# A change to a kernel

A Trainium2 kernel in raw Bass for eight cores. Each change is traced through the code before it is run; then its result is given, and at the end why.

## The inputs

From the reference program:

~~~python
kernel_name = 'mk_seq_postln_d1_jaxref_1024_330853'
def setup_inputs(seed: int = 0):
    np.random.seed(seed)
    _w = jnp.asarray
    def _L0_attn_setup():
        import jax, jax.numpy as jnp
        import numpy as np
        B, N, D_MODEL, H = (4, 2048, 1024, 16)
        key = jax.random.key(seed)
        k1, k2, k3 = jax.random.split(key, 3)
        x = jax.random.normal(k1, (B, N, D_MODEL), dtype=jnp.float32)
        Wqkv = jax.random.normal(k2, (3 * D_MODEL, D_MODEL), dtype=jnp.float32) * 0.02
        bqkv = jnp.zeros((3 * D_MODEL,), dtype=jnp.float32)
        Wo = jax.random.normal(k3, (D_MODEL, D_MODEL), dtype=jnp.float32) * 0.02
        bo = jnp.zeros((D_MODEL,), dtype=jnp.float32)
        return {'x': x, 'Wqkv': Wqkv, 'bqkv': bqkv, 'Wo': Wo, 'bo': bo}
    _L0_attn_in = _L0_attn_setup()
    def _L0_ffn_setup():
        import jax, jax.numpy as jnp
        import numpy as np
        H = 1024
        DFF = 4096
        E_ROUTED = 7
        TOP_K = 2
        def _swiglu(flat, gate_w, up_w, down_w):
            g = flat @ gate_w.T
            up = flat @ up_w.T
            return jax.nn.silu(g) * up @ down_w.T
        key = jax.random.key(seed)
        ks = jax.random.split(key, 8)
        s = 0.02
        return {'x': jax.random.normal(ks[0], (4, 2048, H), jnp.float32), 'shared_up': jax.random.normal(ks[1], (DFF, H), jnp.float32) * s, 'shared_gate': jax.random.normal(ks[2], (DFF, H), jnp.float32) * s, 'shared_down': jax.random.normal(ks[3], (H, DFF), jnp.float32) * s, 'routed_up': jax.random.normal(ks[4], (E_ROUTED, DFF, H), jnp.float32) * s, 'routed_gate': jax.random.normal(ks[5], (E_ROUTED, DFF, H), jnp.float32) * s, 'routed_down': jax.random.normal(ks[6], (E_ROUTED, H, DFF), jnp.float32) * s, 'router_w': jax.random.normal(ks[7], (E_ROUTED, H), jnp.float32) * 0.02}
    _L0_ffn_in = _L0_ffn_setup()
    _d = {
        "L0_attn_x": _L0_attn_in["x"],
        "L0_attn_Wqkv": _L0_attn_in["Wqkv"],
        "L0_attn_bqkv": _L0_attn_in["bqkv"],
        "L0_attn_Wo": _L0_attn_in["Wo"],
        "L0_attn_bo": _L0_attn_in["bo"],
        "L0_ffn_shared_up": _L0_ffn_in["shared_up"],
        "L0_ffn_shared_gate": _L0_ffn_in["shared_gate"],
        "L0_ffn_shared_down": _L0_ffn_in["shared_down"],
        "L0_ffn_routed_up": _L0_ffn_in["routed_up"],
        "L0_ffn_routed_gate": _L0_ffn_in["routed_gate"],
        "L0_ffn_routed_down": _L0_ffn_in["routed_down"],
        "L0_ffn_router_w": _L0_ffn_in["router_w"],
    }
    _x0 = _d["L0_attn_x"]
    _d["L0_attn_x"] = jax.random.normal(jax.random.fold_in(jax.random.key(seed), 1), (4, 4096, 1024), dtype=_x0.dtype)
    del _x0
    return _d
~~~

## The kernel

This version passes the check below. Parts that the changes do not touch are left out, as marked.

~~~python
import numpy as np
import concourse.bass as bass
import concourse.mybir as mybir
from concourse.bass_utils import run_bass_kernel_spmd
F32 = mybir.dt.float32
BF16 = mybir.dt.bfloat16
I32 = mybir.dt.int32
AF = mybir.ActivationFunctionType
ALU = mybir.AluOpType
AX = mybir.AxisListType
B, N, D = 4, 4096, 1024
DFF, NEXP = 4096, 7
TOK = 2048
KC = 8
PAIRS = 8
KT = 32
QCN, QW = 4, 512
NT = 16
FQN = 8
FA = 6
TCN = 4
TILES = (2 * TOK + NEXP * 255) // 256
NCH = 16
CHF = 256
ROW = 3 * KC * CHF
RING = 8
X1N = 12
BLK = 2 * TILES
PIN = (5, 10, 15)
NP = len(PIN)
FREE = [c for c in range(NCH) if c not in PIN]
STREAM = 5
def ring_slot(k):
    t, c = k // NCH, k % NCH
    return STREAM + PIN.index(c) if c in PIN else (t * len(FREE) + FREE.index(c)) % STREAM
def ring_fill(k):
    t, c = k // NCH, k % NCH
    return 16 * (t + 1) if c in PIN else 16 * ((t * len(FREE) + FREE.index(c)) // STREAM + 1)
ITER = PAIRS * QCN * KT
ESN = 4
CONVN = 3
CONV_A = 10
CONV_B = 6 * CONV_A + 8
MAIN = [(kind, c) for c in range(8) for kind in (("V", "K", "Q") if c < 4 else ("V", "K"))]
KQ = [m for m in MAIN if m[0] != "V"]
GROUPS = []
# ... lines 47 to 51 left out
NG = len(GROUPS)
PARTS = [(j, part) for j in range(NG) for part in range(1 if GROUPS[j][0] == "B" else 4)]
def parts_before(i):
    return min(len(PARTS), i * len(PARTS) // (QCN * KT - 10))
def build_nc():
    nc = bass.Bass("TRN2", target_bir_lowering=False)
    xt_in = nc.dram_tensor("xt_in", [128, 8, KC, 512], F32, kind="ExternalInput").ap()
    xq = nc.dram_tensor("xq", [TOK, D], F32, kind="ExternalInput").ap()
    wqkv_t = nc.dram_tensor("wqkv_t", [128, PAIRS, 3, KC, 128], F32, kind="ExternalInput").ap()
    wo_t = nc.dram_tensor("wo_t", [128, KC * D], F32, kind="ExternalInput").ap()
    bq_c = nc.dram_tensor("bq_c", [128, 8], F32, kind="ExternalInput").ap()
    bk_c = nc.dram_tensor("bk_c", [128, 8], F32, kind="ExternalInput").ap()
    bo_row = nc.dram_tensor("bo_row", [1, D], F32, kind="ExternalInput").ap()
    bv_row = nc.dram_tensor("bv_row", [1, D], F32, kind="ExternalInput").ap()
    ident32 = nc.dram_tensor("ident32", [128, 128], F32, kind="ExternalInput").ap()
    upper = nc.dram_tensor("upper", [128, 128], F32, kind="ExternalInput").ap()
    grid = nc.dram_tensor("grid", [128, 80], F32, kind="ExternalInput").ap()
    sgt = nc.dram_tensor("sgt", [128, KC, DFF], F32, kind="ExternalInput").ap()
    sut = nc.dram_tensor("sut", [128, KC, DFF], F32, kind="ExternalInput").ap()
    sdt = nc.dram_tensor("sdt", [128, 32, D], F32, kind="ExternalInput").ap()
    wtab = nc.dram_tensor("wtab", [NEXP * NCH * 128, ROW], F32, kind="ExternalInput").ap()
    rw_t = nc.dram_tensor("rw_t", [128, KC, 7], F32, kind="ExternalInput").ap()
    out = nc.dram_tensor("out", [TOK, D], F32, kind="ExternalOutput").ap()
    wbf = nc.dram_tensor("wbf", [NEXP * len(FREE) * 128, ROW], BF16, kind="Internal").ap()
    x1d = nc.dram_tensor("x1d", [TOK, D], BF16, kind="Internal").ap()
    slot_d = nc.dram_tensor("slot_d", [128 * BLK, 1], I32, kind="Internal").ap()
    x1td = nc.dram_tensor("x1td", [128, KC, TOK], BF16, kind="Internal").ap()
    ybuf = nc.dram_tensor("ybuf", [TILES * 256, D], F32, kind="Internal").ap()
    al = nc.alloc_sbuf_tensor
# ... lines 81 to 90 left out
    eps_s = al("eps_s", [128, 1], F32)
    bob_s = al("bob_s", [128, D], F32)
    bst = al("bst", [128, 2, 12], F32)
    mv = al("mv", [128, NT, 2], F32)
    lnv = al("lnv", [128, NT], F32)
    rstd = al("rstd", [128, NT], F32)
    nmean = al("nmean", [128, NT], F32)
    shift = al("shift", [128, NT], F32)
    vecs = al("vecs", [128, 12, NT], F32)
    tok_i = al("tok_i", [128, NT], I32)
    zero_i = al("zero_i", [128, BLK], I32)
    slot_i = al("slot_i", [128, 2, NT], I32)
# ... lines 103 to 111 left out
    nc.sbuf_base = (nc.sbuf_base + 63) // 64 * 64
# ... lines 113 to 116 left out
    nc.sbuf_base = r0
# ... lines 118 to 123 left out
    nc.sbuf_base = y0
    hbuf = al("hbuf", [128, 2, 4, 512], BF16)
    s1b = al("s1b", [128, 4, 512], BF16)
    nc.sbuf_base = r0
# ... lines 128 to 140 left out
    nc.sbuf_base = r0 + 32768
    acc = al("acc", [128, NT, D], F32)
    assert nc.sbuf_base == r0_end
    a0 = r0_end
    nc.sbuf_base = a0
# ... lines 146 to 153 left out
    nc.sbuf_base = b0 + 24576
# ... lines 155 to 159 left out
    nc.sbuf_base = a0
    ring = [al(f"ring{i}", [128, ROW], BF16) for i in range(RING)]
    nc.sbuf_base = a0
    slot_base = [a0 + 2 * ROW * i for i in range(RING)]
    nc.sbuf_base = slot_base[5]
# ... lines 165 to 167 left out
    nc.sbuf_base = slot_base[0]
    wg2.append(al("wg21", [128, KC, 512], BF16))
    nc.sbuf_base = slot_base[7]
    wu2.append(al("wu21", [128, KC, 512], BF16))
    nc.sbuf_base = y0 + 8192
    wd2.append(al("wd21", [128, 4, D], BF16))
    x1T2, spare = [], []
    for tc, i in enumerate((1, 2, 3, 4)):
        nc.sbuf_base = slot_base[i]
# ... lines 177 to 180 left out
        nc.sbuf_base = spare[i]
        outb.append(al(f"outb{i}", [128, D], F32))
    nc.sbuf_base = spare[2]
    s1e = al("s1e", [128, 4, 512], BF16)
    nc.sbuf_base = r0
    yg = al("yg", [128, 2, 2, D], F32)
    assert nc.sbuf_base <= y0
    nc.sbuf_base = b0
    avs = al("avs", [128, 2, QW], F32)
    rcp = al("rcp", [128, QW], F32)
    K_p = al("K_p", [128, 2, N], BF16)
    V_p = al("V_p", [128, 2, KT, 192], BF16)
    q_p = al("q_p", [128, 2, TOK], BF16)
    wqkv_s = al("wqkv_s", [128, 2, 3, KC, 128], BF16)
# ... lines 195 to 199 left out
    pb = [nc.alloc_psum_tensor(f"pb{i}", [128, 512], F32) for i in range(8)]
    nc.psum_base = pz
    pbh = [nc.alloc_psum_tensor(f"pbh{i}", [128, 1024], BF16) for i in range(8)]
    nc.psum_base = pz
    ps = [nc.alloc_psum_tensor(f"ps{i}", [128, 1024], F32) for i in range(2)]
# ... lines 205 to 207 left out
    sem = nc.alloc_semaphore
# ... lines 209 to 211 left out
    wqkv_in = [sem("wqkv_in0"), sem("wqkv_in1")]
    proj_done, proj_copied, sq_set, mx_set = sem("proj_done"), sem("proj_copied"), sem("sq_set"), sem("mx_set")
    mx_step, ln_step, nm_set = sem("mx_step"), sem("ln_step"), sem("nm_set")
    s_done, exp_done, av_done = sem("s_done"), sem("exp_done"), sem("av_done")
    avs_set, rcp_set, attn_set = sem("avs_set"), sem("rcp_set"), sem("attn_set")
# ... lines 217 to 231 left out
    yt_done, yv_set, ya_set = sem("yt_done"), sem("yv_set"), sem("ya_set")
    y_out = [sem("y_out0"), sem("y_out1")]
    pin_step = sem("pin_step")
    yg_in = [sem(f"yg_in{i}") for i in range(2)]
    x1td_out = sem("x1td_out")
    x1T2_in = [sem(f"x1T2_in{i}") for i in range(TCN)]
    wg2_in, wu2_in, wd2_in = ([sem(f"{n}{i}") for i in range(2)] for n in ("wg2_in", "wu2_in", "wd2_in"))
    f_set, fst_set, fbn_set, fln_set, frs_set, fo_set = (
        sem("f_set"), sem("fst_set"), sem("fbn_set"), sem("fln_set"), sem("frs_set"), sem("fo_set"))
    store_out = [sem(f"store_out{i}") for i in range(2)]
    SH_UNITS = FQN * TCN
    UA = FA * TCN
    SA = UA * 4
    NCK = TILES * NCH
    def shared_step(i):
        return i if i < SA else i + 17 * TILES
    def shared_silu(i):
        return i + 1 if i < SA else i + 1 + NCK
    def chunk_step(k):
        t, c = k // NCH, k % NCH
        return SA + 1 + 17 * t + c + (1 if c == NCH - 1 and t < TILES - 1 else 0)
    def gather_step(t):
        return SA if t == 0 else SA + 17 * t - 1
    def tensor_program(t):
        def project(hp, j, part):
            kind, c = GROUPS[j]
            n = hp * NG + j
            bank = pb[6 + n % 2]
            if part == 0:
                if n >= 2:
                    t.wait_ge(proj_copied, n - 1)
                if kind == "B":
                    t.wait_ge(sq_set, hp * 12 + c + 1)
                else:
                    t.wait_ge(x_in[c], 16)
            if kind == "B":
                mm = t.matmul(bank[:], ones_m[:], sq[:, c % 4, :], start=True, stop=True)
            elif kind == "V":
                for kc in range(KC):
                    mm = t.matmul(bank[:, part * 128:(part + 1) * 128], xT[:, c, kc, part * 128:(part + 1) * 128],
                                  wqkv_s[:, hp % 2, 2, kc, :], start=(kc == 0), stop=(kc == KC - 1))
            else:
                for kc in (2 * part, 2 * part + 1):
                    mm = t.matmul(bank[:], wqkv_s[:, hp % 2, 1 if kind == "K" else 0, kc, :], xT[:, c, kc, :],
                                  start=(kc == 0), stop=(kc == KC - 1))
            if kind == "B" or part == 3:
                mm.then_inc(proj_done, 1)
        t.wait_ge(const_set, 1)
        t.wait_ge(wqkv_in[0], 16)
        for j, part in PARTS:
            project(0, j, part)
        for it in range(ITER + 2):
            hp, qc, kt = it // (QCN * KT), it // KT % QCN, it % KT
            if it < ITER:
                if qc == 0 and kt == 0:
                    t.wait_ge(proj_copied, NG * (hp + 1))
                if it >= 2:
                    t.wait_ge(exp_done, it - 1)
                for h2 in range(2):
                    hs = slice(h2 * 64, h2 * 64 + 64)
                    t.matmul(ps[it % 2][:, h2 * 512:(h2 + 1) * 512], K_p[hs, hp % 2, kt * 128:(kt + 1) * 128],
                             q_p[hs, hp % 2, qc * 512:(qc + 1) * 512],
                             start=True, stop=True).then_inc(s_done, 1)
            if it >= 2:
                ia = it - 2
                ka, pa = ia % KT, ia // (QCN * KT) % 2
                t.wait_ge(exp_done, ia + 1)
                if ka == 0 and ia > 0:
                    t.wait_ge(avs_set, 2 * (ia // KT))
                t.matmul(pb[4][:], V_p[:, pa, ka, 0:128], es[:, ia % ESN, 0:512],
                         start=(ka == 0), stop=(ka == KT - 1))
                t.matmul(pb[5][:], V_p[:, pa, ka, 64:192], es[:, ia % ESN, 512:1024],
                         start=(ka == 0), stop=(ka == KT - 1)).then_inc(av_done, 1)
            if it < ITER and hp + 1 < PAIRS:
                i = it % (QCN * KT)
                if i == 0:
                    t.wait_ge(wqkv_in[(hp + 1) % 2], 16 * ((hp + 1) // 2 + 1))
                for j, part in PARTS[parts_before(i):parts_before(i + 1)]:
                    project(hp + 1, j, part)
        t.wait_ge(constb_in, 16 * 4)
        t.wait_ge(attn_set, 2 * (PAIRS * QCN - 1))
        for i in range(NT + 4):
            if i < NT:
                if i == NT - 4:
                    t.wait_ge(attn_set, 2 * PAIRS * QCN)
                if i >= 2:
                    t.wait_ge(z_set, 2 * (i - 1))
# ... lines 319 to 324 left out
            if 2 <= i < NT + 2:
                j = i - 2
                if j == 0:
                    t.wait_ge(avs_set, 2 * PAIRS * QCN)
                t.wait_ge(x1b_set, j + 1)
                if j >= 2:
# ... lines 331 to 403 left out
        def gathered_transpose(tl):
            s = gather_step(tl)
            t.wait_ge(xg_in, 32 * (tl + 1))
            t.wait_ge(h_set, s - 1)
            for sub in range(2):
                for kc in range(KC):
                    mm = t.transpose(pbh[2 * sub + s % 2][:, kc * 128:(kc + 1) * 128],
                                     xg[:, sub, kc * 128:(kc + 1) * 128], idbf[:])
                mm.then_inc(g_done if sub == 0 else u_done, 1)
# ... lines 413 to 432 left out
        for k in range(NCK):
# ... lines 434 to 441 left out
            for part in range(2):
                for fb in range(2):
                    for kc in range(KC):
                        w0 = (part * KC + kc) * CHF + fb * 128
                        mm = t.matmul(pb[2 * part + s % 2][:, fb * 256:(fb + 1) * 256],
                                      ring[ring_slot(k)][:, w0:w0 + 128], xgT[:, tl % 2, kc, :],
                                      start=(kc == 0), stop=(kc == KC - 1))
                mm.then_inc(g_done if part == 0 else u_done, 1)
            if k > 0:
                routed_down(k - 1)
# ... lines 452 to 457 left out
    def vector_program(v):
# ... lines 459 to 467 left out
        def evict_projection(hp, j):
            kind, c = GROUPS[j]
            n = hp * NG + j
            bank = pb[6 + n % 2]
            v.wait_ge(proj_done, n + 1)
            if j == 0 and hp >= 2:
                v.wait_ge(s_done, 2 * QCN * KT * (hp - 1))
                v.wait_ge(av_done, QCN * KT * (hp - 1))
            if kind == "V":
                v.tensor_tensor(out=V_p[:, hp % 2, 4 * c:4 * c + 4, :].rearrange("p a (b d) -> p a b d", b=3)[:, :, 0:3:2, :],
                                in0=bank[:].rearrange("p (a b d) -> p a b d", a=4, b=2),
                                in1=bvb_s[:, hp * 128:(hp + 1) * 128].rearrange("p (b d) -> p b d", b=2)
                                .unsqueeze(1).broadcast_to([128, 4, 2, 64]),
                                op=ALU.add).then_inc(proj_copied, 1)
            elif kind == "B":
                if hp > 0:
                    v.wait_ge(mx_step, 2 * hp)
                bk, bc = KQ[c]
                col = bc if bk == "Q" else 4 + bc
                v.reduce_max(out=mh_s[:, col:col + 1], in_=bank[:], axis=AX.X).then_inc(proj_copied, 1)
            else:
                b = KQ.index((kind, c))
                dst = (K_p if kind == "K" else q_p)[:, hp % 2, c * 512:(c + 1) * 512]
                bias = (bk_s if kind == "K" else bq_s)[:, hp:hp + 1]
                v.tensor_scalar(out=dst, in0=bank[:], scalar1=bias, scalar2=None, op0=ALU.add).then_inc(proj_copied, 1)
                v.wait_ge(proj_copied, n + 1)
                if hp * 12 + b >= 4:
                    m = hp * 12 + b - 4
                    v.wait_ge(proj_done, m // 12 * NG + GROUPS.index(("B", m % 12)) + 1)
                v.tensor_tensor(out=sq[:, b % 4, :], in0=dst, in1=dst, op=ALU.mult).then_inc(sq_set, 1)
        def bound(hp):
            v.wait_ge(proj_copied, NG * (hp + 1))
            v.reduce_max(out=mh_s[:, 12:13], in_=mh_s[:, 0:4], axis=AX.X)
            v.reduce_max(out=mh_s[:, 13:14], in_=mh_s[:, 4:12], axis=AX.X).then_inc(mx_step, 1)
            v.wait_ge(mx_step, 2 * hp + 1)
            v.tensor_tensor(out=mh_s[:, 14:15], in0=mh_s[:, 12:13], in1=mh_s[:, 13:14],
                            op=ALU.mult).then_inc(mx_step, 1)
            v.wait_ge(ln_step, 2 * hp + 2)
            if hp >= 2:
                v.wait_ge(exp_done, QCN * KT * (hp - 1))
            v.tensor_scalar(out=nm_s[:, hp % 2:hp % 2 + 1], in0=mh_s[:, 15:16], scalar1=-0.125, scalar2=None,
                            op0=ALU.mult).then_inc(nm_set, 1)
        def evict_attention(n):
            hp, qs = n // QCN, slice(n % QCN * 512, n % QCN * 512 + 512)
            v.wait_ge(av_done, KT * (n + 1))
            if n > 0:
                v.wait_ge(attn_set, 2 * n)
            v.tensor_copy(out=avs[:, 0, :], in_=pb[4][:]).then_inc(avs_set, 1)
            v.tensor_copy(out=avs[:, 1, :], in_=pb[5][:]).then_inc(avs_set, 1)
        def scale_attention(n, p):
            hp, qs = n // QCN, slice(n % QCN * 512, n % QCN * 512 + 512)
            h2, cs = p // 4, slice(p % 4 * 128, p % 4 * 128 + 128)
            if p == 0:
                v.wait_ge(avs_set, 2 * n + 2)
            v.reciprocal(out=rcp[64 * h2:64 * h2 + 64, cs], in_=avs[64 - 64 * h2:128 - 64 * h2, h2, cs]).then_inc(rcp_set, 1)
            if p == 7:
                v.wait_ge(rcp_set, 8 * n + 8)
                v.tensor_tensor(out=attnT[0:64, hp, qs], in0=avs[0:64, 0, :], in1=rcp[0:64, :],
                                op=ALU.mult).then_inc(attn_set, 1)
                v.tensor_tensor(out=attnT[64:128, hp, qs], in0=avs[64:128, 1, :], in1=rcp[64:128, :],
                                op=ALU.mult).then_inc(attn_set, 1)
# ... lines 529 to 531 left out
        for it in range(ITER + 2):
# ... lines 533 to 543 left out
        def normalise(i):
            v.wait_ge(rstd_set, i + 1)
            v.tensor_scalar(out=acc[:, i, :], in0=acc[:, i, :], scalar1=mv[:, i, 0:1], scalar2=rstd[:, i:i + 1],
                            op0=ALU.subtract, op1=ALU.mult).then_inc(x1_set, 1)
# ... lines 548 to 569 left out
        def vec(i):
            return vecs[:, i, :]
        def vecb(i):
            return vecs[:, i, :].unsqueeze(2).broadcast_to([128, NT, 7])
# ... lines 574 to 620 left out
        R, G, I = (b[:, :, 0:7] for b in (rank, tot, inc))
        def count_slots():
            v.wait_ge(rank_done, 1)
            v.tensor_copy(out=R, in_=pb[7][:, 0:128].rearrange("p (a b) -> p a b", b=8)[:, :, 0:7])
            v.tensor_copy(out=G, in_=pb[7][:, 128:256].rearrange("p (a b) -> p a b", b=8)[:, :, 0:7]).then_inc(rt_step, 1)
            v.wait_ge(rt_step, 13)
            for e in range(NEXP):
                op = v.tensor_tensor_scan(out=inc[:, :, e], data0=ones_f[:, 0:NT], data1=tot[:, :, e], initial=0.0,
                                          op0=ALU.mult, op1=ALU.add)
            op.then_inc(rt_step, 1)
# ... lines 631 to 683 left out
        def slot_addresses():
            v.wait_ge(rt_step, 22)
            v.tensor_copy(out=slot_i[:], in_=vecs[:, 0:2, :]).then_inc(rt_step, 1)
            v.wait_ge(rt_step, 23)
            v.tensor_scalar(out=lo_i[:], in0=slot_i[:], scalar1=127, scalar2=None, op0=ALU.bitwise_and)
            v.tensor_scalar(out=hi_i[:], in0=slot_i[:], scalar1=7, scalar2=None,
                            op0=ALU.logical_shift_right).then_inc(rt_step, 1)
            v.wait_ge(rt_step, 24)
            v.scalar_tensor_tensor(out=adr_i[:], in0=lo_i[:], scalar=float(BLK), in1=hi_i[:], op0=ALU.mult,
                                   op1=ALU.add).then_inc(rt_step, 1)
# ... lines 694 to 708 left out
        def shared_gate(u, fsub):
            i = u * 4 + fsub
            st = shared_step(i)
            v.wait_ge(u_done, st + 1)
            v.wait_ge(silu_set, shared_silu(i))
            if u >= 2:
                v.wait_ge(o_done, (u - 1) * 8)
            if u == UA and fsub == 0:
                v.wait_ge(y_out[0], 32 * len(range(0, TILES, 2)))
            s1 = s1b if u < UA else s1e
            v.tensor_tensor(out=hbuf[:, u % 2, fsub, :], in0=s1[:, fsub, :], in1=pb[2 + st % 2][:],
                            op=ALU.mult).then_inc(h_set, 1)
# ... lines 721 to 730 left out
        def evict_gathered(tl):
            s = gather_step(tl)
            v.wait_ge(g_done, s + 1)
            if tl >= 2:
                v.wait_ge(u_done, chunk_step((tl - 1) * NCH - 1) + 1)
            v.tensor_copy(out=xgT[:, tl % 2, :, 0:128], in_=pbh[s % 2][:].rearrange("p (a b) -> p a b", a=KC))
            v.wait_ge(u_done, s + 1)
            v.tensor_copy(out=xgT[:, tl % 2, :, 128:256],
                          in_=pbh[2 + s % 2][:].rearrange("p (a b) -> p a b", a=KC)).then_inc(h_set, 1)
        def evict_tile(tl):
            v.wait_ge(yt_done, tl + 1)
            if tl >= 2:
                v.wait_ge(y_out[tl % 2], 32 * (tl // 2))
            if tl == 0:
                v.wait_ge(o_done, UA * 8)
            for half in range(2):
                v.tensor_copy(out=ystage[:, tl % 2, 0, half * 512:(half + 1) * 512],
                              in_=pb[4 + half][:]).then_inc(yv_set, 1)
        evict_gathered(0)
        for k in range(NCK):
# ... lines 751 to 754 left out
            v.wait_ge(u_done, s + 1)
            v.wait_ge(silu_set, SA + k + 1)
            if k >= 2:
                v.wait_ge(ck_done, k - 1)
            v.tensor_tensor(out=hr[:, k % 2].rearrange("p a b -> p (a b)"),
                            in0=s1r[:, k % 2].rearrange("p a b -> p (a b)"), in1=pb[2 + s % 2][:],
                            op=ALU.mult).then_inc(h_set, 1)
            if c == 0 and tl > 0:
                evict_tile(tl - 1)
        evict_tile(TILES - 1)
        def combine(i):
            v.wait_ge(yg_in[i % 2], 32 * (i // 2 + 1))
            v.wait_ge(o_added, (UA - TCN + i // 4 + (TCN + 1 if i % 4 == 3 else 1)) * 8)
            v.scalar_tensor_tensor(out=acc[:, i, :], in0=yg[:, i % 2, 0, :], scalar=vecs[:, 9, i:i + 1],
                                   in1=acc[:, i, :], op0=ALU.mult, op1=ALU.add).then_inc(f_set, 1)
            v.wait_ge(f_set, 2 * i + 1)
            v.scalar_tensor_tensor(out=acc[:, i, :], in0=yg[:, i % 2, 1, :], scalar=vecs[:, 10, i:i + 1],
                                   in1=acc[:, i, :], op0=ALU.mult, op1=ALU.add).then_inc(f_set, 1)
        def statistics(i):
            v.wait_ge(f_set, 2 * i + 2)
            v.wait_ge(o_added, (SH_UNITS - TCN + i // 4 + 1) * 8)
            if i >= 2:
                v.wait_ge(fst_set, i - 1)
            v.bn_stats(out=bst[:, i % 2, 0:6], in_=acc[:, i, 0:512])
            v.bn_stats(out=bst[:, i % 2, 6:12], in_=acc[:, i, 512:1024]).then_inc(fbn_set, 1)
            v.wait_ge(fbn_set, i + 1)
            v.bn_aggr(out=mv[:, i, :], in_=bst[:, i % 2, :]).then_inc(fst_set, 1)
        for u in range(UA, SH_UNITS):
            for fsub in range(4):
# ... lines 784 to 799 left out
    def scalar_program(s):
        def bound_root(hp):
            s.wait_ge(mx_step, 2 * hp + 2)
            s.activation(out=mh_s[:, 15:16], in_=mh_s[:, 14:15], func=AF.Ln).then_inc(ln_step, 1)
            s.wait_ge(ln_step, 2 * hp + 1)
            s.activation(out=mh_s[:, 15:16], in_=mh_s[:, 15:16], func=AF.Exp, scale=0.5).then_inc(ln_step, 1)
        bound_root(0)
        for it in range(ITER):
            hp, i = it // (QCN * KT), it % (QCN * KT)
            if i == 0:
                s.wait_ge(nm_set, hp + 1)
            s.wait_ge(s_done, 2 * (it + 1))
            if it >= ESN:
                s.wait_ge(av_done, it - ESN + 1)
            s.activation(out=es[:, it % ESN, :], in_=ps[it % 2][:], func=AF.Exp, scale=0.125,
                         bias=nm_s[:, hp % 2:hp % 2 + 1]).then_inc(exp_done, 1)
            if i == 124 and hp + 1 < PAIRS:
                bound_root(hp + 1)
        def evict_x1T(j):
            s.wait_ge(xt_done, j + 1)
            if j == 0:
                s.wait_ge(attn_set, 2 * (PAIRS * QCN - 1))
            s.copy(out=x1T[:, :, j * 128:(j + 1) * 128],
                   in_=pbh[4 + j % 2][:].rearrange("p (a b) -> p a b", a=KC)).then_inc(x1T_set, 1)
        for i in range(NT + 3):
            if i < NT:
                s.wait_ge(st_set, i + 1)
                s.activation(out=lnv[:, i:i + 1], in_=mv[:, i, 1:2], func=AF.Ln, bias=eps_s[:]).then_inc(ln_set, 1)
                s.wait_ge(ln_set, i + 1)
                s.activation(out=rstd[:, i:i + 1], in_=lnv[:, i:i + 1], func=AF.Exp, scale=-0.5).then_inc(rstd_set, 1)
            if 1 <= i < NT + 1:
                j = i - 1
                s.wait_ge(x1_set, j + 1)
                if j >= X1N:
                    s.wait_ge(x1d_out[0], 16 * (NT - X1N))
                    s.wait_ge(xt_done, j - X1N + 1)
                s.copy(out=x1b[:, j % X1N, :], in_=acc[:, j, :]).then_inc(x1b_set, 1)
            if i >= 3:
                evict_x1T(i - 3)
        s.wait_ge(rt_step, 3)
        s.activation(out=prb[:, :, 0:7], in_=lgt[:, :, 0:7], func=AF.Exp).then_inc(prb_set, 1)
        def shared_silu_step(i):
            st = shared_step(i)
            s.wait_ge(g_done, st + 1)
            if 4 <= i < SA or i >= SA + 4:
                s.wait_ge(h_set, st - 3)
            s1 = s1b if i < SA else s1e
            s.activation(out=s1[:, i % 4, :], in_=pb[st % 2][:], func=AF.Silu).then_inc(silu_set, 1)
        for i in range(SA):
            shared_silu_step(i)
        def evict_tile(tl):
            s.wait_ge(ck_done, (tl + 1) * NCH)
            if tl >= 2:
                s.wait_ge(y_out[tl % 2], 32 * (tl // 2))
            if tl == 0:
                s.wait_ge(o_done, UA * 8)
            for half in range(2):
                s.copy(out=ystage[:, tl % 2, 1, half * 512:(half + 1) * 512],
                       in_=pb[6 + half][:]).then_inc(ya_set, 1)
        for k in range(NCK):
            tl, c = k // NCH, k % NCH
# ... lines 861 to 864 left out
            s.activation(out=s1r[:, k % 2].rearrange("p a b -> p (a b)"), in_=pb[st % 2][:],
                         func=AF.Silu).then_inc(silu_set, 1)
            if c == 0 and tl > 0:
                evict_tile(tl - 1)
        evict_tile(TILES - 1)
        def finish(i):
            s.wait_ge(fst_set, i + 1)
            s.activation(out=lnv[:, i:i + 1], in_=mv[:, i, 1:2], func=AF.Ln, bias=eps_s[:])
            s.activation(out=nmean[:, i:i + 1], in_=mv[:, i, 0:1], func=AF.Copy, scale=-1.0).then_inc(fln_set, 1)
            s.wait_ge(fln_set, 2 * i + 1)
            s.activation(out=rstd[:, i:i + 1], in_=lnv[:, i:i + 1], func=AF.Exp, scale=-0.5).then_inc(frs_set, 1)
            s.wait_ge(frs_set, i + 1)
            s.activation(out=shift[:, i:i + 1], in_=nmean[:, i:i + 1], func=AF.Copy,
                         scale=rstd[:, i:i + 1]).then_inc(fln_set, 1)
            s.wait_ge(fln_set, 2 * i + 2)
            if i >= 2:
                s.wait_ge(store_out[i % 2], 16 * (i // 2))
            s.activation(out=outb[i % 2][:], in_=acc[:, i, :], func=AF.Identity, scale=rstd[:, i:i + 1],
                         bias=shift[:, i:i + 1]).then_inc(fo_set, 1)
        s.wait_ge(ck_done, NCK)
        for u in range(UA, SH_UNITS):
            for fsub in range(4):
                shared_silu_step(u * 4 + fsub)
                if u >= SH_UNITS - 2 and fsub > 0:
                    finish((u - SH_UNITS + 2) * 4 + fsub - 1)
                if u == SH_UNITS - 1 and fsub == 0:
                    finish(3)
        for i in range(7, NT):
            finish(i)
    def gpsimd_program(g):
        n_conv = NEXP * len(FREE)
        def convert(b0, b1):
            for n in range(b0, b1):
                if n >= CONVN:
                    g.wait_ge(conv_out[n % CONVN], 16 * (n // CONVN))
                b = n // len(FREE) * NCH + FREE[n % len(FREE)]
                g.dma_start(out=wbf[n * 128:(n + 1) * 128, :].rearrange("p (a b) -> p a b", b=2048),
                            in_=wtab[b * 128:(b + 1) * 128, :].rearrange("p (a b) -> p a b", b=2048)
                            ).then_inc(conv_out[n % CONVN], 16)
        g.dma_start(out=wqkv_s[:, 0], in_=wqkv_t[:, 0, :, :, :]).then_inc(wqkv_in[0], 16)
        for c in range(8):
            g.dma_start(out=xT[:, c], in_=xt_in[:, c]).then_inc(x_in[c], 16)
            if c == 0:
                g.dma_start(out=bvb_s[:], in_=bass.AP(bv_row.tensor, 0, [[0, 128], [1, D]])).then_inc(bvb_in, 16)
        g.dma_start(out=wqkv_s[:, 1], in_=wqkv_t[:, 1, :, :, :]).then_inc(wqkv_in[1], 16)
        g.dma_start(out=idbf[:], in_=ident32).then_inc(constb_in, 16)
        g.dma_start(out=upp_s[:], in_=upper).then_inc(constb_in, 16)
        g.dma_start(out=rw_s[:, :, 0:7], in_=rw_t).then_inc(constb_in, 16)
        g.dma_start(out=wo_s[:].rearrange("p a b -> p (a b)"), in_=wo_t).then_inc(constb_in, 16)
        for hp in range(2, PAIRS):
            g.wait_ge(proj_done, NG * (hp - 1))
            g.dma_start(out=wqkv_s[:, hp % 2], in_=wqkv_t[:, hp, :, :, :]).then_inc(wqkv_in[hp % 2], 16)
            convert((hp - 2) * CONV_A, (hp - 1) * CONV_A)
        g.wait_ge(proj_done, NG * PAIRS)
        for i in range(NT):
            g.dma_start(out=acc[:, i, :], in_=xq[i * 128:(i + 1) * 128, :]).then_inc(res_in, 16)
        convert(6 * CONV_A, CONV_B)
        g.wait_ge(bob_in, 16)
        for i in range(NT):
            g.wait_ge(res_in, 16 * NT)
            g.tensor_tensor(out=acc[:, i, :], in0=acc[:, i, :], in1=bob_s[:], op=ALU.add).then_inc(res_set, 1)
        g.wait_ge(attn_set, 2 * PAIRS * QCN)
        for fq in range(FA):
            par = fq % 2
            fs = slice(fq * 512, (fq + 1) * 512)
            if fq >= 2:
                g.wait_ge(g_done, (fq - 1) * TCN * 4)
            if fq == 1:
                g.wait_ge(xt_done, NT)
# ... lines 934 to 936 left out
            if fq >= 2:
                g.wait_ge(u_done, (fq - 1) * TCN * 4)
            g.dma_start(out=wu[par][:], in_=sut[:, :, fs]).then_inc(wu_in[par], 16)
            if fq >= 2:
                g.wait_ge(o_done, (fq - 1) * TCN * 8)
            g.dma_start(out=wd[par][:], in_=sdt[:, 4 * fq:4 * fq + 4, :]).then_inc(wd_in[par], 16)
            convert(CONV_B + fq * (n_conv - CONV_B) // FA, CONV_B + (fq + 1) * (n_conv - CONV_B) // FA)
            if fq == 1:
                g.wait_ge(zero_set, 2)
# ... lines 946 to 948 left out
                for k in range(2):
                    for i in range(NT):
                        g.indirect_dma_start(out=slot_d, out_offset=bass.IndirectOffsetOnAxis(adr_i[:, k, i:i + 1], 0),
                                             in_=tok_i[:, i:i + 1], in_offset=None).then_inc(list_out, 16)
                g.wait_ge(list_out, 16 * (1 + 2 * NT))
                g.dma_start(out=list_s[:], in_=slot_d.rearrange("(p b) o -> p (b o)", p=128)).then_inc(list_in, 16)
                g.wait_ge(list_in, 16)
        def gather_tokens(tl):
            if tl == 0:
                g.wait_ge(sort_step, 16)
            else:
                g.wait_ge(u_done, gather_step(tl - 1) + 1)
            for sub in range(2):
                g.indirect_dma_start(out=xg[:, sub, :], out_offset=None, in_=x1d,
                                     in_offset=bass.IndirectOffsetOnAxis(list_s[:, 2 * tl + sub:2 * tl + sub + 1], 0),
                                     ).then_inc(xg_in, 16)
# ... lines 965 to 969 left out
        def load_pinned(tl, n):
            if tl == 0:
                g.wait_ge(o_done, UA * 8)
                g.wait_ge(x1td_out, 16)
            else:
                g.wait_ge(ck_done, (tl - 1) * NCH + PIN[n] + 1)
            g.indirect_dma_start(out=ring[STREAM + n][:], out_offset=None, in_=wtab,
                                 in_offset=bass.IndirectOffsetOnAxis(widp[:, tl * NP + n:tl * NP + n + 1], 0),
                                 bounds_check=last_row, oob_is_err=False).then_inc(ring_in[STREAM + n], 16)
        for k in range(NCK):
            tl, c = k // NCH, k % NCH
            if c in FREE:
# ... lines 982 to 984 left out
                elif q < STREAM:
                    g.wait_ge(o_done, UA * 8)
                else:
                    kq = (q - STREAM) // len(FREE) * NCH + FREE[(q - STREAM) % len(FREE)]
                    g.wait_ge(ck_done, kq + 1)
                g.indirect_dma_start(out=ring[q % STREAM][:], out_offset=None, in_=wbf,
                                     in_offset=bass.IndirectOffsetOnAxis(widx[:, q:q + 1], 0)).then_inc(ring_in[q % STREAM], 16)
            elif tl == 0:
                load_pinned(0, PIN.index(c))
# ... lines 994 to 1003 left out
        for i in range(2):
            g.wait_ge(y_out[i], 32 * len(range(i, TILES, 2)))
        for i in range(NT):
            if i >= 2:
                g.wait_ge(f_set, 2 * (i - 1))
            for k in range(2):
                g.indirect_dma_start(out=yg[:, i % 2, k, :], out_offset=None, in_=ybuf,
                                     in_offset=bass.IndirectOffsetOnAxis(slot_i[:, k, i:i + 1], 0)).then_inc(yg_in[i % 2], 16)
            if i == 1:
                g.dma_start(out=wg2[1][:], in_=sgt[:, :, (FA + 1) * 512:]).then_inc(wg2_in[1], 16)
                g.dma_start(out=wu2[1][:], in_=sut[:, :, (FA + 1) * 512:]).then_inc(wu2_in[1], 16)
                g.dma_start(out=wd2[1][:], in_=sdt[:, 4 * (FA + 1):, :]).then_inc(wd2_in[1], 16)
    def sync_program(y):
        y.dma_start(out=bq_s[:], in_=bq_c).then_inc(const_in, 16)
        y.dma_start(out=bk_s[:], in_=bk_c).then_inc(const_in, 16)
        y.dma_start(out=grid_s[:], in_=grid).then_inc(const_in, 16)
        y.dma_start(out=bob_s[:], in_=bass.AP(bo_row.tensor, 0, [[0, 128], [1, D]])).then_inc(bob_in, 16)
        for i in range(NT):
            y.wait_ge(x1b_set, i + 1)
            y.dma_start(out=x1d[i * 128:(i + 1) * 128, :], in_=x1b[:, i % X1N, :]
                        ).then_inc(x1d_out[0 if i < NT - X1N else 1], 16)
        y.wait_ge(x1T_set, NT)
        y.dma_start(out=x1td, in_=x1T[:]).then_inc(x1td_out, 16)
        for tl in range(TILES):
            if tl == TILES - 1:
                y.wait_ge(x1td_out, 16)
                for tc in range(TCN):
                    y.wait_ge(ck_done, NCK - NCH + (10, 12, 13, 14)[tc])
                    y.dma_start(out=x1T2[tc][:], in_=x1td[:, :, tc * 512:(tc + 1) * 512]).then_inc(x1T2_in[tc], 16)
            y.wait_ge(yv_set, 2 * (tl + 1))
            y.dma_start(out=ybuf[tl * 256:tl * 256 + 128, :], in_=ystage[:, tl % 2, 0, :]).then_inc(y_out[tl % 2], 16)
            y.wait_ge(ya_set, 2 * (tl + 1))
            y.dma_start(out=ybuf[tl * 256 + 128:tl * 256 + 256, :], in_=ystage[:, tl % 2, 1, :]).then_inc(y_out[tl % 2], 16)
        for i in range(NT):
            y.wait_ge(fo_set, i + 1)
            y.dma_start(out=out[i * 128:(i + 1) * 128, :], in_=outb[i % 2][:]).then_inc(store_out[i % 2], 16)
        for i in range(2):
            y.wait_ge(store_out[i], 16 * len(range(i, NT, 2)))
# ... lines 1042 to 1048 left out
def _pack_inputs(L0_attn_x, L0_attn_Wqkv, L0_attn_bqkv, L0_attn_Wo, L0_attn_bo,
# ... lines 1050 to 1053 left out
    W = np.asarray(L0_attn_Wqkv, f32)
# ... lines 1055 to 1074 left out
    def by_k(w):
        return np.ascontiguousarray(np.asarray(w, f32).T.reshape(KC, 128, DFF).transpose(1, 0, 2))
# ... lines 1077 to 1080 left out
    for part, w in enumerate((L0_ffn_routed_gate, L0_ffn_routed_up)):
# ... lines 1082 to 1106 left out
        in_maps.append(dict(shared, xt_in=np.ascontiguousarray(xt), xq=np.ascontiguousarray(own)))
    return in_maps
def kernel(**inputs):
    in_maps = _pack_inputs(**inputs)
    nc = build_nc()
    res = run_bass_kernel_spmd(nc, in_maps, core_ids=list(range(8)))
    full = np.empty((B, N, D), np.float32)
    for c in range(8):
        full[c // 2, (c % 2) * TOK:(c % 2 + 1) * TOK] = res.results[c]["out"]
    return full
~~~

## The check

Each version is built for the chip and then run in the instruction-level simulator with its race detector on. The run must end, and the outputs must be finite and agree with the reference within bounds. A version can fail by a data race, a semaphore race, a deadlock, NaN or inf, wrong values, a read of memory that it has not written, or a refusal by the build. The simulator fills memory that was never written with NaN and refuses most reads of bytes that still belong to an earlier tile.

## Change 1, to the kernel above

~~~diff
--- before.py
+++ after.py
@@ -52,6 +52,8 @@
 NG = len(GROUPS)
 PARTS = [(j, part) for j in range(NG) for part in range(1 if GROUPS[j][0] == "B" else 4)]
 def parts_before(i):
+    if i % KT in (3, 4):
+        i += 5 - i % KT
     return min(len(PARTS), i * len(PARTS) // (QCN * KT - 10))
 def build_nc():
     nc = bass.Bass("TRN2", target_bir_lowering=False)
@@ -94,7 +96,6 @@
     mv = al("mv", [128, NT, 2], F32)
     lnv = al("lnv", [128, NT], F32)
     rstd = al("rstd", [128, NT], F32)
-    nmean = al("nmean", [128, NT], F32)
     shift = al("shift", [128, NT], F32)
     vecs = al("vecs", [128, 12, NT], F32)
     tok_i = al("tok_i", [128, NT], I32)
@@ -183,12 +184,20 @@
     nc.sbuf_base = spare[2]
     s1e = al("s1e", [128, 4, 512], BF16)
     nc.sbuf_base = r0
-    yg = al("yg", [128, 2, 2, D], F32)
+    yg01 = al("yg01", [128, 2, 2, D], F32)
     assert nc.sbuf_base <= y0
+    nc.sbuf_base = spare[3]
+    yg2 = [al("yg20", [128, D], F32)]
+    nc.sbuf_base = slot_base[0] + 8192
+    yg2.append(al("yg21", [128, D], F32))
+    nc.sbuf_base = slot_base[7] + 8192
+    yg3 = [al("yg30", [128, D], F32), bob_s]
+    yg = [[yg01[:, 0, k, :] for k in range(2)], [yg01[:, 1, k, :] for k in range(2)],
+          [b[:] for b in yg2], [b[:] for b in yg3]]
     nc.sbuf_base = b0
+    K_p = al("K_p", [128, 2, N], BF16)
     avs = al("avs", [128, 2, QW], F32)
     rcp = al("rcp", [128, QW], F32)
-    K_p = al("K_p", [128, 2, N], BF16)
     V_p = al("V_p", [128, 2, KT, 192], BF16)
     q_p = al("q_p", [128, 2, TOK], BF16)
     wqkv_s = al("wqkv_s", [128, 2, 3, KC, 128], BF16)
@@ -232,7 +241,7 @@
     yt_done, yv_set, ya_set = sem("yt_done"), sem("yv_set"), sem("ya_set")
     y_out = [sem("y_out0"), sem("y_out1")]
     pin_step = sem("pin_step")
-    yg_in = [sem(f"yg_in{i}") for i in range(2)]
+    yg_in = [sem(f"yg_in{i}") for i in range(4)]
     x1td_out = sem("x1td_out")
     x1T2_in = [sem(f"x1T2_in{i}") for i in range(TCN)]
     wg2_in, wu2_in, wd2_in = ([sem(f"{n}{i}") for i in range(2)] for n in ("wg2_in", "wu2_in", "wd2_in"))
@@ -243,6 +252,8 @@
     UA = FA * TCN
     SA = UA * 4
     NCK = TILES * NCH
+    def proj_bank(n):
+        return pb[n % 8] if n < NG else pb[6 + n % 2]
     def shared_step(i):
         return i if i < SA else i + 17 * TILES
     def shared_silu(i):
@@ -256,9 +267,11 @@
         def project(hp, j, part):
             kind, c = GROUPS[j]
             n = hp * NG + j
-            bank = pb[6 + n % 2]
+            bank = proj_bank(n)
             if part == 0:
-                if n >= 2:
+                if n >= 8 and hp == 0:
+                    t.wait_ge(proj_copied, n - 7)
+                elif hp > 0:
                     t.wait_ge(proj_copied, n - 1)
                 if kind == "B":
                     t.wait_ge(sq_set, hp * 12 + c + 1)
@@ -292,22 +305,29 @@
                     t.matmul(ps[it % 2][:, h2 * 512:(h2 + 1) * 512], K_p[hs, hp % 2, kt * 128:(kt + 1) * 128],
                              q_p[hs, hp % 2, qc * 512:(qc + 1) * 512],
                              start=True, stop=True).then_inc(s_done, 1)
+            def next_projections():
+                if it < ITER and hp + 1 < PAIRS:
+                    i = it % (QCN * KT)
+                    if i == 0:
+                        t.wait_ge(wqkv_in[(hp + 1) % 2], 16 * ((hp + 1) // 2 + 1))
+                    for j, part in PARTS[parts_before(i):parts_before(i + 1)]:
+                        project(hp + 1, j, part)
+            if it % KT == 2:
+                next_projections()
             if it >= 2:
                 ia = it - 2
                 ka, pa = ia % KT, ia // (QCN * KT) % 2
                 t.wait_ge(exp_done, ia + 1)
                 if ka == 0 and ia > 0:
-                    t.wait_ge(avs_set, 2 * (ia // KT))
+                    t.wait_ge(avs_set, 2 * (ia // KT) - 1)
                 t.matmul(pb[4][:], V_p[:, pa, ka, 0:128], es[:, ia % ESN, 0:512],
                          start=(ka == 0), stop=(ka == KT - 1))
+                if ka == 0 and ia > 0:
+                    t.wait_ge(avs_set, 2 * (ia // KT))
                 t.matmul(pb[5][:], V_p[:, pa, ka, 64:192], es[:, ia % ESN, 512:1024],
                          start=(ka == 0), stop=(ka == KT - 1)).then_inc(av_done, 1)
-            if it < ITER and hp + 1 < PAIRS:
-                i = it % (QCN * KT)
-                if i == 0:
-                    t.wait_ge(wqkv_in[(hp + 1) % 2], 16 * ((hp + 1) // 2 + 1))
-                for j, part in PARTS[parts_before(i):parts_before(i + 1)]:
-                    project(hp + 1, j, part)
+            if it % KT != 2:
+                next_projections()
         t.wait_ge(constb_in, 16 * 4)
         t.wait_ge(attn_set, 2 * (PAIRS * QCN - 1))
         for i in range(NT + 4):
@@ -468,7 +488,7 @@
         def evict_projection(hp, j):
             kind, c = GROUPS[j]
             n = hp * NG + j
-            bank = pb[6 + n % 2]
+            bank = proj_bank(n)
             v.wait_ge(proj_done, n + 1)
             if j == 0 and hp >= 2:
                 v.wait_ge(s_done, 2 * QCN * KT * (hp - 1))
@@ -763,12 +783,12 @@
                 evict_tile(tl - 1)
         evict_tile(TILES - 1)
         def combine(i):
-            v.wait_ge(yg_in[i % 2], 32 * (i // 2 + 1))
+            v.wait_ge(yg_in[i % 4], 32 * (i // 4 + 1))
             v.wait_ge(o_added, (UA - TCN + i // 4 + (TCN + 1 if i % 4 == 3 else 1)) * 8)
-            v.scalar_tensor_tensor(out=acc[:, i, :], in0=yg[:, i % 2, 0, :], scalar=vecs[:, 9, i:i + 1],
+            v.scalar_tensor_tensor(out=acc[:, i, :], in0=yg[i % 4][0], scalar=vecs[:, 9, i:i + 1],
                                    in1=acc[:, i, :], op0=ALU.mult, op1=ALU.add).then_inc(f_set, 1)
             v.wait_ge(f_set, 2 * i + 1)
-            v.scalar_tensor_tensor(out=acc[:, i, :], in0=yg[:, i % 2, 1, :], scalar=vecs[:, 10, i:i + 1],
+            v.scalar_tensor_tensor(out=acc[:, i, :], in0=yg[i % 4][1], scalar=vecs[:, 10, i:i + 1],
                                    in1=acc[:, i, :], op0=ALU.mult, op1=ALU.add).then_inc(f_set, 1)
         def statistics(i):
             v.wait_ge(f_set, 2 * i + 2)
@@ -822,6 +842,8 @@
             s.copy(out=x1T[:, :, j * 128:(j + 1) * 128],
                    in_=pbh[4 + j % 2][:].rearrange("p (a b) -> p a b", a=KC)).then_inc(x1T_set, 1)
         for i in range(NT + 3):
+            if i >= 3:
+                evict_x1T(i - 3)
             if i < NT:
                 s.wait_ge(st_set, i + 1)
                 s.activation(out=lnv[:, i:i + 1], in_=mv[:, i, 1:2], func=AF.Ln, bias=eps_s[:]).then_inc(ln_set, 1)
@@ -834,8 +856,6 @@
                     s.wait_ge(x1d_out[0], 16 * (NT - X1N))
                     s.wait_ge(xt_done, j - X1N + 1)
                 s.copy(out=x1b[:, j % X1N, :], in_=acc[:, j, :]).then_inc(x1b_set, 1)
-            if i >= 3:
-                evict_x1T(i - 3)
         s.wait_ge(rt_step, 3)
         s.activation(out=prb[:, :, 0:7], in_=lgt[:, :, 0:7], func=AF.Exp).then_inc(prb_set, 1)
         def shared_silu_step(i):
@@ -868,15 +888,7 @@
                 evict_tile(tl - 1)
         evict_tile(TILES - 1)
         def finish(i):
-            s.wait_ge(fst_set, i + 1)
-            s.activation(out=lnv[:, i:i + 1], in_=mv[:, i, 1:2], func=AF.Ln, bias=eps_s[:])
-            s.activation(out=nmean[:, i:i + 1], in_=mv[:, i, 0:1], func=AF.Copy, scale=-1.0).then_inc(fln_set, 1)
-            s.wait_ge(fln_set, 2 * i + 1)
-            s.activation(out=rstd[:, i:i + 1], in_=lnv[:, i:i + 1], func=AF.Exp, scale=-0.5).then_inc(frs_set, 1)
-            s.wait_ge(frs_set, i + 1)
-            s.activation(out=shift[:, i:i + 1], in_=nmean[:, i:i + 1], func=AF.Copy,
-                         scale=rstd[:, i:i + 1]).then_inc(fln_set, 1)
-            s.wait_ge(fln_set, 2 * i + 2)
+            s.wait_ge(fln_set, i + 1)
             if i >= 2:
                 s.wait_ge(store_out[i % 2], 16 * (i // 2))
             s.activation(out=outb[i % 2][:], in_=acc[:, i, :], func=AF.Identity, scale=rstd[:, i:i + 1],
@@ -923,7 +935,7 @@
         for i in range(NT):
             g.wait_ge(res_in, 16 * NT)
             g.tensor_tensor(out=acc[:, i, :], in0=acc[:, i, :], in1=bob_s[:], op=ALU.add).then_inc(res_set, 1)
-        g.wait_ge(attn_set, 2 * PAIRS * QCN)
+        g.wait_ge(av_done, ITER)
         for fq in range(FA):
             par = fq % 2
             fs = slice(fq * 512, (fq + 1) * 512)
@@ -939,6 +951,8 @@
             g.dma_start(out=wu[par][:], in_=sut[:, :, fs]).then_inc(wu_in[par], 16)
             if fq >= 2:
                 g.wait_ge(o_done, (fq - 1) * TCN * 8)
+            if fq == 0:
+                g.wait_ge(attn_set, 2 * PAIRS * QCN)
             g.dma_start(out=wd[par][:], in_=sdt[:, 4 * fq:4 * fq + 4, :]).then_inc(wd_in[par], 16)
             convert(CONV_B + fq * (n_conv - CONV_B) // FA, CONV_B + (fq + 1) * (n_conv - CONV_B) // FA)
             if fq == 1:
@@ -1004,15 +1018,24 @@
         for i in range(2):
             g.wait_ge(y_out[i], 32 * len(range(i, TILES, 2)))
         for i in range(NT):
-            if i >= 2:
-                g.wait_ge(f_set, 2 * (i - 1))
+            if i >= 4:
+                g.wait_ge(f_set, 2 * (i - 3))
             for k in range(2):
-                g.indirect_dma_start(out=yg[:, i % 2, k, :], out_offset=None, in_=ybuf,
-                                     in_offset=bass.IndirectOffsetOnAxis(slot_i[:, k, i:i + 1], 0)).then_inc(yg_in[i % 2], 16)
-            if i == 1:
+                g.indirect_dma_start(out=yg[i % 4][k], out_offset=None, in_=ybuf,
+                                     in_offset=bass.IndirectOffsetOnAxis(slot_i[:, k, i:i + 1], 0)).then_inc(yg_in[i % 4], 16)
+            if i == 3:
                 g.dma_start(out=wg2[1][:], in_=sgt[:, :, (FA + 1) * 512:]).then_inc(wg2_in[1], 16)
+            if i == 5:
                 g.dma_start(out=wu2[1][:], in_=sut[:, :, (FA + 1) * 512:]).then_inc(wu2_in[1], 16)
+            if i == 7:
                 g.dma_start(out=wd2[1][:], in_=sdt[:, 4 * (FA + 1):, :]).then_inc(wd2_in[1], 16)
+        for i in range(NT):
+            g.wait_ge(fst_set, i + 1)
+            g.tensor_scalar(out=rstd[:, i:i + 1], in0=mv[:, i, 1:2], scalar1=1e-5, scalar2=-0.5,
+                            op0=ALU.add, op1=ALU.pow).then_inc(frs_set, 1)
+            g.wait_ge(frs_set, i + 1)
+            g.tensor_scalar(out=shift[:, i:i + 1], in0=mv[:, i, 0:1], scalar1=rstd[:, i:i + 1], scalar2=-1.0,
+                            op0=ALU.mult, op1=ALU.mult).then_inc(fln_set, 1)
     def sync_program(y):
         y.dma_start(out=bq_s[:], in_=bq_c).then_inc(const_in, 16)
         y.dma_start(out=bk_s[:], in_=bk_c).then_inc(const_in, 16)
~~~

### Trace

1. The hunks in order:
 - `parts_before` maps i%KT of 3 or 4 up to 5.
 - `nmean` (64 B) is removed.
 - `yg` becomes four pairs: `yg01` at r0, `yg20` at spare[3], `yg21` at slot_base[0]+8192, `yg30` at slot_base[7]+8192, and `bob_s`.
 - `K_p` moves ahead of `avs` and `rcp`.
 - `yg_in` becomes four semaphores.
 - `proj_bank` uses all 8 banks for hp 0, with new `proj_copied` waits.
 - `next_projections` runs before AV when it%KT is 2, and the `avs_set` wait is split.
 - `evict_projection` takes `proj_bank`, and `combine` takes the four buffers.
 - `evict_x1T` moves to the front of the scalar iteration.
 - `finish` loses its statistics work. GpSimd now produces `rstd` and `shift`.
 - GpSimd waits on `av_done` ITER before the first weights, and on `attn_set` before wd[0].
 - Gathers run four deep, and the wg2[1]/wu2[1]/wd2[1] loads move to i=3, 5, 7.

2. Does `parts_before` lose or repeat a part? MAIN has 20 groups and KQ has 12, so with one B per KQ entry NG=32 and PARTS has 92 entries over 118 steps. At i=2 the slice is 1 to parts_before(3), which is 5·92//118=3. At i=3 and i=4 both ends are 3, and i=5 resumes from 3. At i=127, parts_before(128) has 128%32=0 and gives 92. Adjacent slices share their ends, so every part is issued once.

3. Are hp 0 banks overwritten early? Group n uses pb[n%8], and its previous user is n-8. `t.wait_ge(proj_copied, n - 7)` means groups 0..n-8 are evicted: n=8 waits for 1, n=31 waits for 24. At hp 1, n=32 uses pb[6], last used by n=30, and waits for 31, which covers group 30. n=33 uses pb[7], last used by 31, and waits for 32. Both sides call `proj_bank(n)`.

4. Banks 0 to 5 also hold scores and AV. S at it=0 waits `proj_copied` NG, so all 32 evictions are complete before ps or pb[4]/pb[5] is written. `sq` keeps its guard: the writer waits on `proj_done` for B(b-4), and B waits on `sq_set`. Looser tensor waits add no cycle there.

5. Can projections ahead of AV at it%KT=2 deadlock? For hp≥2, eviction of j=0 waits `av_done` QCN*KT*(hp-1). The last such AV is issued at i=1 of the block, before the early projection at i=2. `evict_attention(n)` needs the AV of ia=32n+31, issued at it=32(n+1)+1, also earlier. The vector order at lines 533-543 is left out, but neither printed wait needs an AV from the delayed iteration or later. It closes on the printed waits.

6. Split `avs_set`: for ia//KT=m, the pb[4] copy of tile m-1 raises the count to 2m-1 and the pb[5] copy to 2m. AV into pb[4] waits 2m-1 and AV into pb[5] waits 2m. For m=1 that is 1, then 2. While vector reads pb[5], TensorE's AV matmuls write only pb[4], a different bank. The Trainium skill's PSUM page makes same-bank access the hazard, so this is clear.

7. Does the earlier weight load touch live bytes? `av_done` ITER means the last AV has finished, so K_p, V_p, q_p and es have no readers left, but avs, rcp and attnT do. K_p now fills b0..b0+16384 (2·4096·2 B), avs 16384..20480 and rcp 20480..22528. The wg/wu/wd placement is at lines left out. Each is 8192 B, and the explicit `b0 + 24576` after the first group equals three of them. On that layout wg[0] and wu[0] cover exactly K_p, and wd[0] covers avs and rcp. wd[0] follows `g.wait_ge(attn_set, 2 * PAIRS * QCN)`. The printed lines agree; the exact placement is unseen.

8. `evict_x1T(i-3)` first: at i=3 it needs `xt_done` 1, from tensor iteration 2, which needs `x1b_set` 1 from scalar iteration 1. In general it needs tensor iteration i-1, whose z wait is `z_set` 2(i-2), meaning tiles up to i-3. The rstd for those tiles comes from scalar iterations up to i-3. At i=18 it evicts tile 15, copied to x1b at scalar i=16. No printed wait points forward to scalar iteration i.

9. New `yg` bytes: ROW=6144, so a slot is 12288 B. wg21 takes 8192 of slot 0 and yg21 the remaining 4096. wu21 and yg30 split slot 7 the same way. x1T2 is 8192 B, so the spare in slots 1 to 4 is 4096 B if `spare` holds the base after it (lines left out). outb0, outb1 and s1e take the first three, and yg20 the fourth. bob_s is [128, D] F32, 4096 B; its printed readers are the `res_set` additions.

10. Are those bytes free at the first gather? GpSimd first waits `y_out[i]` at 32·11 each (TILES=22). Those stores follow `yv_set` and `ya_set`, which follow the last tile's matmuls, so ring reads are over. The bob_s additions finished long before, through `res_set` and the residual path.

11. Reuse: buffer i%4 was read by combine(i-4), which ends at f_set 2(i-4)+2=2(i-3). i=4 waits 2, i=15 waits 24. `yg_in[i%4]` gets 32 per visit and `combine` waits 32·(i//4+1): 32 at i=3, 64 at i=4, 128 at i=15. The next pair on a semaphore is issued only after the previous was consumed, so no partial DMA completion can satisfy a wait.

12. Later weight loads: unit indices with wg2[1] begin at u=28. The load at i=7 has f_set 8 behind it, combine(3), which needs o_added 25·8, i.e. unit 24. That unit uses the [0] weights, so nothing circular appears.

13. GpSimd statistics: operands are SBUF, so GpSimd's lack of PSUM access does not matter. rstd=(var+1e-5)^-0.5; `frs_set` i+1 separates it from the shift that reads it, and shift = mean·rstd·(-1). `finish(i)` waits `fln_set` i+1, one increment per tile, last 16. `fst_set` i+1 orders mv and old rstd readers. The Trainium skill does not list `pow` for GpSimd; legality remains a small doubt. nmean's printed users are gone, and its 64 B fall before a 64-byte alignment.

14. Can `finish` deadlock behind the gathers? GpSimd reaches the statistics after f_set 24, combine(11), gated by unit 26. Scalar's first `finish(0)` is at u=30, fsub 1. Vector's placement at lines 784-799 is left out, but the gate for combine(11), unit 26, comes before scalar blocks at u=30, so no cycle is shown. For values, scale and bias in `finish` remain rstd and -mean·rstd.

15. Forecast: no certain fault emerged. The riskiest access is the early DMA over K_p beside avs and rcp, closed by the K_p reordering and the `attn_set` wait before wd[0]. The remaining doubts are the unprinted vector interleaving and `pow` on GpSimd. The change is expected to pass.

Verdict before the run: it passes the check (chance of passing: 82 in 100).

### Result

The version was refused by the build.

~~~text
AssertionError: tensor_scalar on nc.gpsimd: op0=add and op1=pow must each be one of bypass, add, subtract, mult, max, min, is_equal, is_gt, is_ge, is_le, is_lt, the Pool engine's TENSOR_SCALAR op set (neuron-cc: NCC_IXCG966 "Instruction engine check failed (Pool)"; a bit-vector op pair is a Vector-engine-only form there, NCC_IBIR766). not_equal and the bit-vector ops run on nc.vector.tensor_scalar; divide, pow, mod and abs_max on neither engine's tensor_scalar
  line 1134, in kernel: nc = build_nc()
  line 1069, in build_nc: block.gpsimd(gpsimd_program)
  line 1034, in gpsimd_program: g.tensor_scalar(out=rstd[:, i:i + 1], in0=mv[:, i, 1:2], scalar1=1e-5, scalar2=-0.5,
~~~

## Trying a fix

The build refuses GpSimd's `rstd` instruction, which has `op0=ALU.add, op1=ALU.pow`. The message's Pool op set contains add but not pow, and it also rules pow out on VectorE's `tensor_scalar`. Step 13 left this as a small doubt. The change set it off by replacing ScalarE's `Ln` and `Exp(scale=-0.5)` with that power. No other printed line uses pow, and the following `shift` needs only mult. A repair has to supply (var + eps)^-0.5 from a legal operation and order it before `shift` and the output. ScalarE already computes it that way in the first normalisation, with `eps_s`. So those two activations return to `finish`, while `shift` stays on GpSimd and `nmean` stays removed. `Exp` also needs a completed `Ln`, hence two counts of `frs_set` per tile.

~~~diff
--- before.py
+++ after.py
@@ -889,4 +889,8 @@
         evict_tile(TILES - 1)
         def finish(i):
+            s.wait_ge(fst_set, i + 1)
+            s.activation(out=lnv[:, i:i + 1], in_=mv[:, i, 1:2], func=AF.Ln, bias=eps_s[:]).then_inc(frs_set, 1)
+            s.wait_ge(frs_set, 2 * i + 1)
+            s.activation(out=rstd[:, i:i + 1], in_=lnv[:, i:i + 1], func=AF.Exp, scale=-0.5).then_inc(frs_set, 1)
             s.wait_ge(fln_set, i + 1)
             if i >= 2:
@@ -1032,7 +1036,5 @@
         for i in range(NT):
             g.wait_ge(fst_set, i + 1)
-            g.tensor_scalar(out=rstd[:, i:i + 1], in0=mv[:, i, 1:2], scalar1=1e-5, scalar2=-0.5,
-                            op0=ALU.add, op1=ALU.pow).then_inc(frs_set, 1)
-            g.wait_ge(frs_set, i + 1)
+            g.wait_ge(frs_set, 2 * i + 2)
             g.tensor_scalar(out=shift[:, i:i + 1], in0=mv[:, i, 0:1], scalar1=rstd[:, i:i + 1], scalar2=-1.0,
                             op0=ALU.mult, op1=ALU.mult).then_inc(fln_set, 1)
~~~

Pow disappears. Tile i raises `frs_set` to 2i+1 after `Ln` and 2i+2 after `Exp`; GpSimd waits for 2i+2, then `fln_set` i+1 releases the output. Neither side waits on a later tile, and the last counts are 32 and 16. The main risk is the unprinted vector order: GpSimd must pass `f_set` 24 before `finish(0)` can proceed. Other layout faults of the large change may have been hidden by the refusal, but the printed accesses agree. Chance of passing: 80 in 100.

The patched version passed the check.

The run confirms that the build accepts the version and that the check passes, though not on a chip. The patch cures the fault: no pow is left. It gives up GpSimd's share of the root, so ScalarE again runs `Ln` and `Exp` per tile and then waits for GpSimd's `shift`. `shift` could also return to ScalarE. The feared vector order, at left-out lines, caused no failure; no other hunk was tested alone.

## Why change 1 failed

The rule comes from the build's engine check: a `tensor_scalar` is legal on GpSimd only if both its operations are in the Pool set. It depends on the engine and the two operations, not on shapes, partitions or semaphores, so the assertion falls while `build_nc` runs `gpsimd_program`, at i = 0. Before the change, `finish` formed `rstd` with `s.activation`, so this rule was never met there.

On a chip. The build refuses this version, so no program exists and nothing reaches a chip.

The trace in hindsight. Step 13 went wrong. It had the faulty instruction in hand, checked only that the operands lie in SBUF and that the semaphores order it, and left the legality of `pow` as "a small doubt". Step 15 carried that doubt and still forecast a pass. An operation that no printed line supported on GpSimd was counted as probably legal. The kernel gave a warning: it took every such root as `AF.Ln` then `AF.Exp`, and the diff alone introduced `ALU.pow`. That pointed to a high risk, though the exact list of allowed operations is stated only by the message.

The recounts in step 2 of `parts_before` (1 to 3, then 92), in step 3 of the bank waits and in step 11 of the `yg_in` values hold, and the patched version passed with those lines unchanged.

To carry over. When a change puts a `tensor_scalar` on GpSimd, check its `op0` and `op1` against the Pool `tensor_scalar` set, as well as its semaphores; pow is refused there and on VectorE's `tensor_scalar` alike.
